# A change to a kernel

A Trainium2 kernel in raw Bass. Each change is traced through the code before it is run; then its result is given, and at the end why.

## The inputs

The reference program's inputs, by name, type and shape:

~~~text
x: float32 [64, 128, 256]
ctx_1024: float32 [64, 128, 256]
L0_attn_W_in: float32 [256, 1024]
L0_attn_conv_w: float32 [512, 1, 4]
L0_attn_conv_b: float32 [512]
L0_attn_W_x: float32 [512, 33]
L0_attn_A_log: float32 [512, 16]
L0_attn_D_skip: float32 [512]
L0_attn_W_out: float32 [512, 256]
L0_attn_gamma: float32 [256]
L0_attn_beta: float32 [256]
L0_xattn_Wq: float32 [256, 256]
L0_xattn_Wk: float32 [256, 256]
L0_xattn_Wv: float32 [256, 256]
L0_ffn_shared_gate: float32 [512, 256]
L0_ffn_shared_up: float32 [512, 256]
L0_ffn_shared_down: float32 [256, 512]
L0_ffn_gate_w: float32 [8, 256, 512]
L0_ffn_up_w: float32 [8, 256, 512]
L0_ffn_down_w: float32 [8, 512, 256]
L0_ffn_router_w: float32 [8, 256]
L0_ffn_routing_bias: float32 [8]
~~~

## The kernel

This version passes the check below. Parts that the changes do not touch are left out, as marked.

~~~python
from collections import namedtuple
from contextlib import ExitStack
import numpy as np
import concourse.bass as bass
from concourse import mybir
F32 = mybir.dt.float32
F32R = mybir.dt.float32r
BF16 = mybir.dt.bfloat16
I32 = mybir.dt.int32
U32 = mybir.dt.uint32
ALU = mybir.AluOpType
ACT = mybir.ActivationFunctionType
# ... lines 13 to 16 left out
EXPERTS, TOP_K, D_FF = 8, 2, 512
# ... lines 18 to 21 left out
GROUPS = SEQS // GS
PAIRS = GROUPS // 2
KM = D_MODEL // P
KI = D_INNER // P
# ... lines 26 to 28 left out
PART = 16
PARTS = SEQ_LEN // PART
ENDS = PARTS - 1
# ... lines 32 to 58 left out
def plan_part(name):
    names = list(PLAN_WIDTHS)
    first = sum(PLAN_WIDTHS[n] for n in names[:names.index(name)])
# ... lines 62 to 73 left out
    return np.concatenate([*token, TOKENS + p, p, owner_step], axis=1).astype(np.float32)
def const_cols(name):
    i = CONSTS.index(name)
    return slice(i * P, (i + 1) * P)
def allocators(nc, ctx, stage):
    return (lambda name, *a: ctx.enter_context(nc.sbuf_tensor(f"{stage}_{name}", *a)),
            lambda name, *a: ctx.enter_context(nc.psum_tensor(f"{stage}_{name}", *a)),
            lambda name: ctx.enter_context(nc.semaphore(f"{stage}_{name}")))
def clear_semaphores(nc):
# ... lines 83 to 96 stand in the diff
        return nc.alloc_sbuf_tensor_at(f"attention_{name}", shape, dtype, offset=SBUF_AT + int(kb * 1024)).ap()
    b = {"x1_first": at("x1_first", -7.75, [P, GS, D_MODEL]), "c_first": at("c_first", 80, [P, KM, GT]),
         "x1_T": at("x1_T", 64, [P, 2, KM, GT], F32R), "c_T": at("c_T", 72, [P, 2, KM, GT], F32R),
         "parts": at("parts", 80, [P, 4, GT]), "turned_qk": at("turned_qk", 88, [P, 2, 2, GT]),
         "x1": at("x1", 140, [P, GS, D_MODEL]), "c_raw": at("c_raw", 144, [P, KM, GT]),
         "v": at("v", 148, [P, GS, D_MODEL]), "ident": at("ident", 192.5, [P, P])}
    for i, name in enumerate(SHARED_TABLES):
        b[name] = at(name, 194.75 if name == "decay" else 158 + i / 2, [P, P])
    for name, kb, width in (("W_q", 128, D_MODEL), ("W_k", 132, D_MODEL), ("W_v", 136, D_MODEL),
                            ("shared_gate", 96, D_FF), ("shared_up", 104, D_FF)):
        b[name] = at(f"{name}_parts", kb, [P, 2, KM, width], F32R)
    b["router"] = at("router_parts", 204.25, [P, KM, 2, EXPERTS], F32R)
    for name, kb, width in (("W_q", 84, D_MODEL), ("W_k", 86, D_MODEL), ("W_v", 88, D_MODEL), ("shared_up", 160, D_FF),
                            ("router", 164, EXPERTS), ("shared_gate", 168, D_FF)):
        b[f"{name}_raw"] = at(f"{name}_raw", kb, [P, KM * width])
    return b
def attention_begin(nc, d, b, ps, sem):
    loaded = {n: sem(f"{n}_loaded") for n in ("x1_first", "c_first", "tables", "next", *SHARED_SPLIT)}
    w_high_ready = sem("w_high_ready")
    w_ready = sem("w_ready")
# ... lines 117 to 120 left out
    c_T_ready = sem("c_T_ready")
# ... lines 122 to 126 left out
    xpos_ready = sem("xpos_ready")
    ps_turn, ps_wide = ps[:, 0:2], ps[:, 2:4]
    ps_rows = ps[:, 5:7].rearrange("p a (b c) -> p (a b) c", b=2)
    SPLITS = len(SHARED_SPLIT)
    def parts_of(name):
        return b["router"].rearrange("p k w e -> p w k e") if name == "router" else b[name]
    def raw_of(name):
        return b[f"{name}_raw"].rearrange("p (k f) -> p k f", k=KM)
    def load_rows(sp):
        sp.dma_start(b["x1_first"], d["x1"][0]).then_inc(loaded["x1_first"], 16)
        sp.dma_start(b["c_first"], d["ctx_T"][0]).then_inc(loaded["c_first"], 16)
# ... lines 138 to 142 left out
    def load_next(sp):
        sp.dma_start(b["c_raw"], d["ctx_T"][1]).then_inc(loaded["next"], 16)
        sp.dma_start(b["x1"], d["x1"][1]).then_inc(loaded["next"], 16)
    def all_loaded(sp, nth):
        sp.wait_ge(loaded["next"], 32 * (nth + 1))
        sp.wait_ge(loaded["tables"], 16 * len(SHARED_TABLES) * (nth + 1))
    def high_of(act, name, nth):
        act.wait_ge(loaded[name], 16 * (nth + 1))
        nc.scalar.activation(parts_of(name)[:, 0], raw_of(name), ACT.Copy).then_inc(w_high_ready, 1)
    def round_x1(act, nth):
        for k in range(KM):
            act.wait_ge(x1_turned, 2 * KM * nth + k + 1)
            nc.scalar.activation(b["x1_T"][:, 0, k], ps_turn[:, k], ACT.Copy).then_inc(x1_high_ready, 1)
    def round_c(act, nth):
        act.wait_ge(loaded["c_first"], 16 * (nth + 1))
        nc.scalar.activation(b["c_T"][:, 0], b["c_first"], ACT.Copy).then_inc(c_high_ready, 1)
    def copy_v(act, nth):
        act.wait_ge(v_done, nth + 1)
        nc.scalar.activation(b["v"], ps_rows, ACT.Copy).then_inc(v_ready, 1)
    def low_of(dve, name, nth):
        dve.wait_ge(w_high_ready, SPLITS * nth + SHARED_SPLIT.index(name) + 1)
        nc.vector.tensor_tensor(parts_of(name)[:, 1], raw_of(name), parts_of(name)[:, 0].bitcast(F32),
                                ALU.subtract).then_inc(w_ready, 1)
    def rest_x1(dve, nth):
        for k in range(KM):
            dve.wait_ge(x1_high_ready, KM * nth + k + 1)
            nc.vector.tensor_tensor(b["x1_T"][:, 1, k], ps_turn[:, k], b["x1_T"][:, 0, k].bitcast(F32),
                                    ALU.subtract).then_inc(x1_T_ready, 1)
    def rest_c(dve, nth):
        dve.wait_ge(c_high_ready, nth + 1)
        nc.vector.tensor_tensor(b["c_T"][:, 1], b["c_first"], b["c_T"][:, 0].bitcast(F32), ALU.subtract
                                ).then_inc(c_T_ready, 1)
    def by_seq(row):
        return row.rearrange("p (s t) -> p s t", s=GS)
    def xpos_parts(dve, which, nth):
# ... lines 178 to 184 stand in the diff
        for i, half, table in ((0, 0, cos), (3, 0, sin), (1, 1, sin), (2, 1, cos)):
            dve.wait_ge(done, 2 * nth + half + 1)
            nc.vector.tensor_tensor(by_seq(b["parts"][:, i]), by_seq(ps_wide[:, half]),
# ... lines 188 to 193 stand in the diff
    def turn_rows(pe, nth, second):
        if second:
            pe.wait_ge(loaded["next"], 32 * (nth + 1))
            pe.wait_ge(q_done, 2 * (nth + 1))
        else:
            pe.wait_ge(loaded["x1_first"], 16 * (nth + 1))
        rows = b["x1"] if second else b["x1_first"]
        for k in range(KM):
            for s in range(GS):
                op = nc.tensor.transpose(ps_turn[:, k, s * P:(s + 1) * P], rows[:, s, k * P:(k + 1) * P], b["ident"])
            op.then_inc(x1_turned, 1)
    def project(pe, name, nth):
        pe.wait_ge(w_ready, SPLITS * nth + SHARED_SPLIT.index(name) + 1)
        if name == "W_q":
            pe.wait_ge(x1_T_ready, KM * (nth + 1))
        else:
            pe.wait_ge(c_T_ready, nth + 1)
        src, done = (b["x1_T"], q_done) if name == "W_q" else (b["c_T"], k_done)
        for half in range(2):
            if name == "W_k":
                pe.wait_ge(parts_ready, 8 * nth + 2 * half + 2)
# ... lines 215 to 218 left out
    def project_v(pe, nth):
        pe.wait_ge(w_ready, SPLITS * nth + SHARED_SPLIT.index("W_v") + 1)
        pe.wait_ge(c_T_ready, nth + 1)
        for s in range(GS):
            for n, (c_part, w_part, k) in enumerate(PASSES):
                op = nc.tensor.matmul(ps_rows[:, s], b["c_T"][:, c_part, k, s * P:(s + 1) * P], b["W_v"][:, w_part, k],
                                      start=(n == 0), stop=(n == len(PASSES) - 1))
        op.then_inc(v_done, 1)
    Begin = namedtuple("Begin", "load_rows load_weight load_tables load_next all_loaded high_of round_x1 round_c copy_v "
                                "low_of rest_x1 rest_c xpos_parts turn_parts turn_rows project project_v x1_T_ready "
                                "x1_turned v_ready parts_ready xpos_ready")
    return Begin(load_rows, load_weight, load_tables, load_next, all_loaded, high_of, round_x1, round_c, copy_v,
                 low_of, rest_x1, rest_c, xpos_parts, turn_parts, turn_rows, project, project_v, x1_T_ready,
                 x1_turned, v_ready, parts_ready, xpos_ready)
def mamba_scan(nc, d, ctx, ps, begin, b, before_stored):
    RING = 4
    PART = 4
    N = D_STATE
    sb, _, sem = allocators(nc, ctx, "mamba_scan")
# ... lines 238 to 268 left out
    c_loaded = [sem(f"c_loaded_{m}") for m in range(N // PART)]
# ... lines 270 to 280 left out
    y_ready = sem("y_ready")
    out_done = sem("out_done")
    sum_ready = sem("sum_ready")
# ... lines 284 to 292 left out
    def sync(sp, same):
        with sp.If(same == 0):
# ... lines 295 to 301 left out
            def body(pair, last):
                for u in range(2):
                    g = 2 * pair + u
                    sp.wait_ge(y_ready, KI * g)
                    sp.dma_start(delta[:, u], d["delta_groups"][g].partition_broadcast(P)).then_inc(delta_loaded[u], 16)
                    sp.dma_start(xc_T[:, u], d["xc_T"][g]).then_inc(xc_loaded[u], 16)
                    for m in range(N // PART):
                        rows = slice(m * PART, (m + 1) * PART)
                        sp.wait_ge(hC_ready, STEPS * g + (m + 1) * PART)
                        for dst, first, loaded in ((b_bc, 0, b_loaded), (c_bc, N, c_loaded)):
                            sp.dma_start(dst[:, rows], d["xp_rows"][first + m * PART:first + (m + 1) * PART, g]
                                         .partition_broadcast(P)).then_inc(loaded[m], 16)
                    sp.wait_ge(y_ready, KI * (g + 1))
                    sp.dma_start(gate_T[:], d["gate_T"][g]).then_inc(gate_loaded, 16)
                    sp.wait_ge(sum_ready, 2 * g)
# ... lines 317 to 321 left out
            for name in SHARED_SPLIT:
                begin.load_weight(sp, name)
            begin.load_tables(sp)
            begin.load_next(sp)
# ... lines 326 to 328 left out
    def gpsimd(pool, same):
        with pool.If(same == 0):
            pool.wait_ge(begin.xpos_ready, 4)
# ... lines 332 to 346 left out
                            pool.wait_ge(h_ready, STEPS * g + i + 1)
                            nc.gpsimd.tensor_tensor(dBx[:, i % RING, :, 1:], by_seq(dx[:, j % 2]), by_seq(b_bc[:, n]),
                                                    ALU.mult).then_inc(dBx_ready, 1)
                    pool.wait_ge(mean_ready, GS * (g + 1))
                    pool.sem_inc(pool_passed, 1)
                    nc.gpsimd.tensor_scalar(rstd[:], mean_var[:, :, 1], LN_EPS, None,
                                            ALU.add).then_inc(var_eps_ready, 1)
                    pool.wait_ge(var_eps_ready, g + 1)
                    nc.gpsimd.tensor_tensor(rstd[:], rstd[:], neg_half[:], ALU.pow).then_inc(rstd_ready, 1)
            in_pairs(pool, body)
            for which in range(2):
                begin.turn_parts(pool, which, 1)
    def scalar(act, same):
        with act.If(same == 0):
            act.wait_ge(begin.v_ready, 1)
            act.sem_inc(entered, 1)
            act.wait_ge(entered, 5)
            act.wait_ge(weights_loaded, 64)
            nc.scalar.activation(a_neg[:], a_log[:], ACT.Exp).then_inc(a_ready, 1)
            act.wait_ge(a_ready, 1)
            nc.scalar.activation(a_neg[:], a_neg[:], ACT.Copy, scale=-1.0).then_inc(a_ready, 1)
            act.wait_ge(a_ready, 2)
            act.wait_ge(zeroed, 3)
            def body(pair, last):
# ... lines 371 to 381 left out
            for name in SHARED_SPLIT:
                begin.high_of(act, name, 1)
            begin.round_c(act, 1)
            begin.round_x1(act, 1)
            begin.copy_v(act, 1)
    def vector(dve, same):
        with dve.If(same == 0):
# ... lines 389 to 393 left out
            dve.sem_inc(y_ready, KI)
            dve.wait_ge(weights_loaded, 64)
            def step_input(g, u, j, nth):
                if j == 0:
                    dve.wait_ge(delta_loaded[u], 16 * nth)
                    dve.wait_ge(xc_loaded[u], 16 * nth)
# ... lines 400 to 409 left out
            def times_c(g, i):
                n = i % N
                if i < N and n % PART == 0:
                    dve.wait_ge(c_loaded[n // PART], 16 * (g + 1))
# ... lines 414 to 417 left out
            def finish_chunk(g, u, j):
# ... lines 419 to 425 left out
                nc.vector.tensor_tensor(y_T[:, j], y_T[:, j], gate_T[:, j], ALU.mult).then_inc(y_ready, 1)
            def body(pair, last):
                for u in range(2):
# ... lines 429 to 442 left out
                    for s in range(0, GS, 2):
                        nc.vector.scalar_tensor_tensor(sum_rows[:, s:s + 2], x_rows[:, s:s + 2], 2.0, ps_out[:, s:s + 2],
                                                       ALU.mult, ALU.add).then_inc(sum_ready, 1)
                    for s in range(GS):
                        dve.wait_ge(sum_ready, 2 * g + s // 2 + 1)
# ... lines 448 to 459 left out
            for name in SHARED_SPLIT:
                begin.low_of(dve, name, 1)
            begin.rest_c(dve, 1)
            begin.rest_x1(dve, 1)
            for which in range(2):
                begin.xpos_parts(dve, which, 1)
    def tensor(pe, same):
        with pe.If(same == 0):
# ... lines 468 to 472 left out
            def body(pair, last):
                for u in range(2):
                    g = 2 * pair + u
                    for i in range(STEPS):
                        j, n = divmod(i, N)
                        if n == 0:
                            pe.wait_ge(y_ready, KI * (g + 1) + max(j - 1, 0))
# ... lines 480 to 482 left out
                    pe.wait_ge(sum_ready, 2 * g)
                    pe.wait_ge(y_ready, KI * (g + 2))
# ... lines 485 to 492 left out
            begin.project(pe, "W_q", 1)
            begin.project(pe, "W_k", 1)
# ... lines 495 to 500 left out
def mask_part(name):
    names = list(MASK_WIDTHS)
    first = sum(MASK_WIDTHS[n] for n in names[:names.index(name)])
    return slice(first, first + MASK_WIDTHS[name])
MASK_UPTO, MASK_AFTER, MASK_SAME, MASK_BLOCK, MASK_STEP, MASK_LATE, MASK_EARLY = (mask_part(n) for n in MASK_WIDTHS)
def front_masks():
    row, col = np.arange(P)[:, None], np.arange(P)[None, :]
    end = np.arange(ENDS)[None, :] * PART + PART - 1
    same = row // PART == col // PART
    late, early = np.repeat(row > end, D_STATE, axis=1), np.repeat(row <= end, D_STATE, axis=1)
# ... lines 511 to 514 left out
def decoder_front(nc, d, same_rows, ps, b, x1_stored):
    KB = 1024
    N, T = D_STATE, SEQ_LEN
    TERMS = 9
    with ExitStack() as ctx:
        _, _, sem = allocators(nc, ctx, "front")
# ... lines 521 to 533 left out
        after = at("after", 12, [P, 2, GS, T], F32R)
# ... lines 535 to 653 left out
        inner_c = sem("inner_c")
# ... lines 655 to 663 left out
        y_ready = sem("y_ready")
        out_done = sem("out_done")
        sum_ready = sem("sum_ready")
# ... lines 667 to 670 left out
        rstd_1_ready = sem("rstd_1_ready")
        shift_1_ready = sem("shift_1_ready")
        x1_ready = sem("x1_ready")
        delta_turned = sem("delta_turned")
        delta_rows_ready = sem("delta_rows_ready")
        delta_stored = sem("delta_stored")
        pe_passed = sem("pe_passed")
        act_passed = sem("act_passed")
        dve_passed = sem("dve_passed")
# ... lines 680 to 686 stand in the diff
        REPS = 16 * 2 * ENDS
        SOFT = 3 + TERMS + 4
        CONSTS = 4 + ENDS + 2
        def is_at(g, n):
            return isinstance(g, int) and g == n
        def early_group(g):
            return isinstance(g, int) and g < 2
        def there(g):
            return not isinstance(g, int) or 0 <= g < GROUPS
# ... lines 696 to 707 left out
        @block.sync
        def _(sp):
            for stored in (*gate_stored, *xc_stored, *xp_stored, *x1_stored):
# ... lines 711 to 777 left out
                for u in range(2):
                    sp.wait_ge(stored[u], each * PAIRS + 16)
            def step(k, u):
                if is_at(k, 1):
                    sp.wait_ge(delta_rows_ready, 1)
                    sp.dma_start(d["delta"].rearrange("(b t) -> b t", b=SEQS), delta_rows).then_inc(delta_stored, 16)
                if is_at(k, LAST_GROUP - 1):
                    sp.wait_ge(x1_stored[0], 32)
                    begin.load_rows(sp)
# ... lines 787 to 797 stand in the diff
                    load_reps(k + 3, 1 - u)
                if there(k) and there(k + 2):
                    sp.wait_ge(skip_added, KI * (k + 1))
                    load_xc(k + 2, u)
                if there(k + 1) and there(k + 3):
# ... lines 803 to 812 stand in the diff
                    sp.wait_ge(y_ready, KI * (k + 1))
                    load_gate(k + 2, u)
                if there(k - 1) and there(k + 1):
                    sp.wait_ge(sum_ready, 2 * k)
                    load_rows(k + 1, 1 - u)
            in_steps(sp, step)
            sp.wait_ge(delta_stored, 16)
            begin.all_loaded(sp, 0)
            sp.wait_ge(choice, CHOSEN)
            scan.sync(sp, sp.value_load(same_rows[0:1, 0:1], min_val=0, max_val=1))
        @block.gpsimd
        def _(pool):
# ... lines 825 to 859 left out
            def apply_gate(k, u, first):
                if first == 0:
                    pool.wait_ge(gate_loaded[u], loads(k, u))
                for j in (first, first + 1):
                    pool.wait_ge(skip_added, KI * k + j + 1)
                    nc.gpsimd.tensor_tensor(y_T[:, u, j], y_T[:, u, j], gate_in[:, u, j], ALU.mult).then_inc(y_ready, 1)
            def step(k, u):
# ... lines 867 to 886 left out
                    pool.wait_ge(rstd_1_ready, g + 1)
                    pool.wait_ge(neg_mean_1_ready, g + 1)
                    nc.gpsimd.tensor_tensor(shift_1, neg_mean_1, rstd_1, ALU.mult).then_inc(shift_1_ready, 1)
                if there(k):
                    apply_gate(k, u, 2)
                if there(k + 2):
                    scale_segment(k + 2)
                if is_at(k, LAST_GROUP + 1):
                    begin.turn_parts(pool, 0, 0)
                if is_at(k, LAST_GROUP + 2):
                    begin.turn_parts(pool, 1, 0)
            in_steps(pool, step)
            pool.wait_ge(choice, CHOSEN)
            scan.gpsimd(pool, pool.value_load(same_rows[0:1, 0:1], min_val=0, max_val=1))
        @block.scalar
        def _(act):
            def normalise(g, u):
                act.wait_ge(shift_ready, g + 1)
                if not early_group(g):
                    act.wait_ge(turned, g - 1)
                for s in range(GS):
                    nc.scalar.activation(x_norm[:, u, s], x_rows[:, u, s], ACT.Identity, scale=rstd[:, u, s:s + 1],
                                         bias=shift[:, u, s:s + 1]).then_inc(norm_ready, 1)
            def evacuate_turned(g):
# ... lines 911 to 1014 left out
            def step(k, u):
                if there(k + 1):
                    g, ug = k + 1, 1 - u
                    act.wait_ge(late_done, g + 1)
                    if not is_at(g, 0):
                        act.wait_ge(off_done, g)
                    nc.scalar.activation(late, seqs(ps_late), ACT.Exp, scale=a_col[:, 0:1]).then_inc(late_exp, 1)
                    act.wait_ge(early_done, g + 1)
                    nc.scalar.activation(early, seqs(ps_early), ACT.Exp, scale=a_col[:, 0:1]).then_inc(early_exp, 1)
                    if not early_group(g):
                        act.wait_ge(y_done, KI * (g - 1))
                    scale_x(g, ug, 0)
                if there(k + 2):
# ... lines 1028 to 1033 stand in the diff
                    act.wait_ge(x1_stored[u], loads(g, u))
                    for s in range(GS):
                        nc.scalar.activation(x1[:, u, s], sum_rows[:, s], ACT.Identity, scale=rstd_1[:, s:s + 1],
                                             bias=shift_1[:, s:s + 1]).then_inc(x1_ready, 1)
                if is_at(k, -2):
                    segments(0, most)
                if there(k + 2):
                    act.wait_ge(scaled, k + 3)
                    nc.scalar.activation(inner, inner, ACT.Exp).then_inc(inner_exp, 1)
                if is_at(k, -1):
                    segments(most, every)
# ... lines 1045 to 1062 stand in the diff
                act.wait_ge(segment_done, 1 if a == 0 else 2)
                nc.scalar.activation(segment[:, a:b].rearrange("p s t -> p (s t)"), ps_segment[:, a * PART:b * PART],
                                     ACT.Copy).then_inc(segment_ready, 1)
            in_steps(act, step)
            act.wait_ge(choice, CHOSEN)
            scan.scalar(act, act.value_load(same_rows[0:1, 0:1], min_val=0, max_val=1))
        @block.vector
        def _(dve):
            dve.sem_inc(tap_done, 2 * TAPS)
            def statistics(g, u):
# ... lines 1073 to 1174 left out
            def step(k, u):
# ... lines 1176 to 1180 left out
                if there(k - 2):
                    g = k - 2
                    for s in range(GS):
                        dve.wait_ge(sum_ready, 2 * g + s // 2 + 1)
                        nc.vector.bn_stats(stats_1[:, s], sum_rows[:, s]).then_inc(stats_1_ready, 1)
                    dve.wait_ge(stats_1_ready, GS * (g + 1))
                    dve.sem_inc(dve_passed, 1)
                    for s in range(GS):
                        nc.vector.bn_aggr(mean_1[:, s], stats_1[:, s]).then_inc(mean_1_ready, 1)
                if there(k):
                    add_skip(k, u, 2)
                if is_at(k, LAST_GROUP):
                    begin.low_of(dve, "W_q", 0)
# ... lines 1194 to 1203 stand in the diff
                    g, ug = k + 1, 1 - u
                    of_b = xp_rows[:, bass.ds(g * GS, GS), 0:N]
                    dve.wait_ge(inner_exp, g + 1)
                    dve.wait_ge(c_rep_loaded[ug], loads(g, ug, 16 * PARTS))
                    nc.vector.tensor_tensor(inner, inner, c_rep[:, ug], ALU.mult).then_inc(inner_c, 1)
                    dve.wait_ge(inner_c, g + 1)
                    nc.vector.tensor_tensor(inner, inner, of_b.unsqueeze(3).to_broadcast([P, GS, N, PART]),
                                            ALU.mult).then_inc(inner_cb, 1)
                    dve.wait_ge(inner_cb, g + 1)
# ... lines 1213 to 1222 left out
                if there(k - 1):
# ... lines 1224 to 1228 left out
                    for s in range(0, GS, 2):
                        out = ps_out_last if is_at(g, LAST_GROUP) else ps_out
                        nc.vector.scalar_tensor_tensor(sum_rows[:, s:s + 2], rows_in[:, ug, s:s + 2], 2.0,
                                                       out[:, s:s + 2], ALU.mult, ALU.add).then_inc(sum_ready, 1)
# ... lines 1233 to 1235 left out
        @block.tensor
        def _(pe):
# ... lines 1238 to 1305 left out
            def turn_x(g, u, first):
                if first == 0:
                    pe.wait_ge(xc_loaded[u], loads(g, u))
                for s in (first, first + 1):
                    if s >= 2:
                        pe.wait_ge(dx_ready, GS * g + s - 1)
                    elif not is_at(g, 0):
# ... lines 1313 to 1316 left out
            def apply(k, u, first):
# ... lines 1318 to 1320 left out
                for j in (first, first + 1):
                    if j >= 2:
                        pe.wait_ge(skip_added, KI * k + j - 1)
                    elif not is_at(k, 0):
# ... lines 1325 to 1336 left out
            def step(k, u):
# ... lines 1338 to 1343 left out
                if is_at(k, LAST_GROUP):
# ... lines 1345 to 1355 left out
                if is_at(k, LAST_GROUP + 1):
                    pe.wait_ge(skip_added, KI * GROUPS)
                    begin.project(pe, "W_q", 0)
                if there(k - 1):
                    g, ug = k - 1, 1 - u
                    out = ps_out_last if is_at(g, LAST_GROUP) else ps_out
                    if is_at(g, LAST_GROUP):
                        pe.wait_ge(begin.x1_T_ready, KM)
                    elif not is_at(g, 0):
                        pe.wait_ge(sum_ready, 2 * g)
                    pe.wait_ge(y_ready, KI * (g + 1))
# ... lines 1367 to 1396 left out
                if is_at(k, LAST_GROUP + 1):
                    begin.project(pe, "W_k", 0)
                    pe.wait_ge(sum_ready, 2 * LAST_GROUP)
                    pe.wait_ge(late_exp, GROUPS)
                    begin.project_v(pe, 0)
                    pe.wait_ge(sum_ready, 2 * GROUPS)
# ... lines 1403 to 1407 left out
ROW = D_MODEL + 16
# ... lines 1409 to 1416 left out
def decoder_back(nc, d, ps, b, x1_stored):
    KB = 1024
    with ExitStack() as ctx:
        _, _, sem = allocators(nc, ctx, "back")
# ... lines 1421 to 1424 left out
        x1_T, c_T, parts, turned_qk, x1_first, x1, c_raw, v, ident = (
            b[n] for n in ("x1_T", "c_T", "parts", "turned_qk", "x1_first", "x1", "c_raw", "v", "ident"))
        w_q, w_k, w_v, w_gate, w_up, router = (b[n] for n in ("W_q", "W_k", "W_v", "shared_gate", "shared_up", "router"))
# ... lines 1428 to 1437 left out
        before = at("before", 195.25, [P, P], BF16)
        ones = at("ones", 195.5, [P, P], BF16)
        pad = at("pad", 195.75, [P, ROW])
# ... lines 1441 to 1469 left out
        ends = at("ends", -5.5, [P, 3, GROUPS * EXPERTS])
# ... lines 1471 to 1491 left out
        end_in, end_more, end_sum = ([at(f"end_{name}_{n}", kb + 2 * n, [P, HALF, D_MODEL]) for n in range(3)]
# ... lines 1493 to 1515 left out
        c_loaded = sem("c_loaded")
# ... lines 1517 to 1521 left out
        pad_ready = sem("pad_ready")
# ... lines 1523 to 1527 left out
        c_T_ready = sem("c_T_ready")
# ... lines 1529 to 1536 left out
        xpos_ready = sem("xpos_ready")
# ... lines 1538 to 1540 left out
        sum_ready = sem("sum_ready")
# ... lines 1542 to 1585 left out
        y_ready = sem("y_ready")
# ... lines 1587 to 1596 left out
        half_stored = sem("half_stored")
        end_sum_ready = sem("end_sum_ready")
        end_loaded = [sem(f"end_loaded_{n}") for n in range(3)]
        end_stats_ready = sem("end_stats_ready")
        end_mean_ready = sem("end_mean_ready")
        end_eps_ready = sem("end_eps_ready")
        end_rstd_ready = sem("end_rstd_ready")
        end_bias_ready = sem("end_bias_ready")
        end_ready = sem("end_ready")
        end_stored = sem("end_stored")
# ... lines 1607 to 1613 stand in the diff
            step((0, 0), None)
            def body(pair, last):
                for u in range(2):
                    g = 2 * pair + u
                    step(None if last and u else (g + 1, 1 - u), (g, u))
            in_pairs(eng, body)
        def is_at(g, n):
            return isinstance(g, int) and g == n
        def early(g):
            return isinstance(g, int) and g < 2
# ... lines 1624 to 1662 left out
        @block.sync
        def _(sp):
            def load_chunk(c):
                of = d["gate_up_w"].rearrange("c p k f -> c p (k f)")
                sp.dma_start(raw[:, chunk_raw(c)].unsqueeze(1), of[bass.ds(c, 1)].rearrange("c p f -> p c f")
                             ).then_inc(raw_loaded[chunk_raw(c)], 16)
            sp.sem_inc(x1_loaded, 32)
            sp.sem_inc(c_loaded, 32)
            sp.dma_start(raw_before, d["consts"][:, const_cols("before")]).then_inc(tables_loaded, 16)
            sp.dma_start(plan[:, 0:PLAN_COLS - EXPERTS], d["plan"].partition_broadcast(P)).then_inc(tables_loaded, 16)
# ... lines 1673 to 1678 stand in the diff
            for name in ("acc", "more"):
                sp.dma_start(d[name][TOKENS:TOKENS + P], pad[:, 0:D_MODEL]).then_inc(pad_stored, 16)
            def load_chunks(*chunks):
                for c in chunks:
                    if c >= EARLY + 3:
                        sp.wait_ge(chunk_ready, c - 2)
                    load_chunk(c)
            def load_w_down(*experts):
                for e in experts:
# ... lines 1688 to 1691 left out
                    "p (h s) c -> p h s c", h=2)).then_inc(base_stored, 16)
            def step(attention, expert):
                if is_at(expert and expert[0], 0):
                    sp.wait_ge(const_ready, 5)
                    load_chunk(0)
                    load_chunks(EARLY + 1, EARLY + 2)
                if attention:
                    a = attention[0]
                    if is_at(a, 1):
# ... lines 1701 to 1708 stand in the diff
                                 ).then_inc(more_cleared, 16)
                if expert:
                    g = expert[0]
                    if is_at(g, GROUPS - 1):
                        sp.wait_ge(x2_ready, GS * GROUPS)
                        load_w_down(0, 1, 2, 3)
                        load_chunks(11, 12, 13, 14)
                        sp.wait_ge(scattered[0], 16 * TOP_K * GS * PAIRS)
                        load_w_down(5)
# ... lines 1718 to 1778 left out
        @block.gpsimd
        def _(pool):
            nc.gpsimd.memset(neg_half, -0.5).then_inc(half_ready, 1)
            pool.sem_inc(xpos_ready, 4)
# ... lines 1783 to 1789 left out
            def step(attention, expert):
                if attention:
                    a = attention[0]
                    for which in range(0 if is_at(a, 0) else 2):
                        pool.wait_ge(parts_ready, 8 * a + 4 * which + 4)
                        pool.wait_ge(scores_done, a)
                        for half, op in enumerate((ALU.subtract, ALU.add)):
                            nc.gpsimd.tensor_tensor(turned_qk[:, which, half], parts[:, 2 * half], parts[:, 2 * half + 1],
                                                    op).then_inc(xpos_ready, 1)
# ... lines 1799 to 1821 left out
            def add(i, r):
                pool.wait_ge(y_ready, i + 1)
# ... lines 1824 to 1853 left out
        @block.scalar
        def _(act):
# ... lines 1856 to 1866 left out
            def round_x1(a):
                for k in range(KM):
                    act.wait_ge(x1_turned, KM * a + k + 1)
                    nc.scalar.activation(x1_T[:, 0, k], ps_turn[:, k], ACT.Copy).then_inc(x1_high_ready, 1)
            def round_c(a):
                act.wait_ge(c_loaded, 16 * (a + 1))
                nc.scalar.activation(c_T[:, 0], c_raw, ACT.Copy).then_inc(c_high_ready, 1)
            def step(attention, expert):
# ... lines 1875 to 1885 left out
                if attention and not is_at(a, GROUPS - 1):
                    if is_at(a, 0):
                        round_x1(1)
                    act.wait_ge(k_done, 2 * (a + 1))
                    round_c(a + 1)
# ... lines 1891 to 1932 left out
                if attention and not (is_at(a, 0) or is_at(a, GROUPS - 1)):
                    round_x1(a + 1)
# ... lines 1935 to 1959 left out
            def half(f, r, last):
                if r == 3:
                    normalise_half(f)
            in_tiles(act, turn_x, up, turn_h, no_tile, half_after=half)
            normalise_half(HALVES - 4)
            for n in range(3):
                end_out_of(n)
        @block.vector
        def _(dve):
# ... lines 1969 to 1974 stand in the diff
            def chunk_low(c):
                dve.wait_ge(chunk_high_ready, c + 1)
                nc.vector.tensor_tensor(w_chunk[:, bass.ds(c, 1), 1], raw[:, chunk_raw(c)].unsqueeze(1),
                                        w_chunk[:, bass.ds(c, 1), 0].bitcast(F32), ALU.subtract
                                        ).then_inc(chunk_ready, 1)
            def w_down_low(e):
                dve.wait_ge(w_down_high_ready[e], 1)
                raw_down = w_down[:, e, 1].bitcast(F32)
                nc.vector.tensor_tensor(w_down[:, e, 1], raw_down, w_down[:, e, 0].bitcast(F32), ALU.subtract
# ... lines 1984 to 1989 left out
            def rest_c(a):
                dve.wait_ge(c_high_ready, a + 1)
                nc.vector.tensor_tensor(c_T[:, 1], c_raw, c_T[:, 0].bitcast(F32), ALU.subtract).then_inc(c_T_ready, 1)
            def xpos_parts(a, which):
                done, cos, sin = ((q_done, "q_cos", "q_sin"), (k_done, "k_cos", "k_sin"))[which]
                dve.wait_ge(xpos_ready, 4 * a + 2 * which)
# ... lines 1996 to 2005 left out
            def sum_rows_of(a):
# ... lines 2007 to 2009 left out
                for s in range(0, GS, 2):
                    nc.vector.tensor_tensor(sum_rows[:, s:s + 2], rows[:, s:s + 2], ps_rows[:, s:s + 2],
                                            ALU.add).then_inc(sum_ready, 1)
            def stats_of(a):
                for s in range(GS):
                    dve.wait_ge(sum_ready, 2 * a + s // 2 + 1)
# ... lines 2016 to 2092 left out
            def expert_out(g, u):
# ... lines 2094 to 2096 left out
                elif not is_at(g, 0):
# ... lines 2098 to 2102 left out
            def plan_tiles():
# ... lines 2104 to 2112 left out
                at_ends = ends[:, 0].rearrange("p (g e) -> p g e", g=GROUPS)
                end_steps = ends[:, 2].rearrange("p (g e) -> p g e", g=GROUPS)
# ... lines 2115 to 2120 left out
                then(nc.vector.tensor_tensor_scan(ends[:, 0], plan[:, PLAN_ONES], opened.rearrange("p g e -> p (g e)"), 0.0,
# ... lines 2122 to 2125 left out
                then(nc.vector.tensor_tensor(ends[:, 1, 0:P - 1], first_rows[:, 1:], first_rows[:, 0:P - 1], ALU.subtract))
                then(nc.vector.memset(ends[:, 1, P - 1:], 0.0))
# ... lines 2128 to 2138 left out
            def name_tiles():
# ... lines 2140 to 2142 left out
                dve.wait_ge(tiles_placed, 2)
                nc.vector.scalar_tensor_tensor(row_low, ps_plan[:, 2], run[:, GROUPS, 0:1], row_at, ALU.add,
                                               ALU.min).then_inc(tiles_placed, 1)
                dve.wait_ge(tiles_placed, 3)
                nc.vector.tensor_scalar(row_first, row_low[0:1], -float(P), 0.0, ALU.add, ALU.max
                                        ).then_inc(tiles_placed, 1)
                nc.vector.tensor_tensor(skipped, row_at, row_low, ALU.subtract).then_inc(tiles_placed, 1)
                dve.wait_ge(tiles_placed, 5)
                nc.vector.scalar_tensor_tensor(spare, skipped, columns[:, 2 * GS + 1:2 * GS + 2],
# ... lines 2152 to 2158 stand in the diff
                dve.wait_ge(pad_ready, 1)
                dve.wait_ge(const_ready, 5)
                nc.vector.tensor_copy(pad[:, TOKEN_COL:TOKEN_COL + 1], columns[:, 2 * GS:2 * GS + 1]
                                      ).then_inc(pad_ready, 1)
            def step(attention, expert):
                if attention:
                    a, ua = attention
                if expert:
                    g, u = expert
                if is_at(attention and a, 0):
                    rest_x1(1)
                elif attention:
# ... lines 2171 to 2178 left out
                elif expert:
# ... lines 2180 to 2187 left out
                        chunk_low(10)
                        pick(g, u)
                    hidden(g, 0)
                if expert:
                    if not attention:
                        place_rows(g, u)
                        plan_tiles()
                    hidden(g, 1)
                    if not attention:
# ... lines 2197 to 2202 stand in the diff
                    chunk_low(EARLY)
                if expert:
                    hidden(g, 2)
                    if not attention:
                        place_tiles()
                if attention:
                    sum_rows_of(a)
                if expert:
                    hidden(g, 3)
# ... lines 2212 to 2214 left out
                    if not attention:
                        name_tiles()
                        chunk_low(12)
                        chunk_low(13)
                        w_down_low(0)
                        w_down_low(1)
                        chunk_low(14)
                last = is_at(attention and a, GROUPS - 1)
                if expert and attention:
# ... lines 2224 to 2232 stand in the diff
                if expert and attention:
                    place_rows(g, u)
                if attention and not last:
                    normalize(a, ua)
                if expert and not attention:
                    chunk_low(15)
                    for e in (5, 4, 7):
                        w_down_low(e)
            in_steps(dve, step)
# ... lines 2242 to 2268 left out
            def down(i, r):
# ... lines 2270 to 2273 left out
                nc.vector.tensor_scalar(y[:, r % 2], ps_y[:, 0:D_MODEL], w_row[:, r:r + 1], None,
                                        ALU.mult).then_inc(y_ready, 1)
# ... lines 2276 to 2326 left out
        @block.tensor
        def _(pe):
# ... lines 2329 to 2346 left out
            def query_and_value(a):
# ... lines 2348 to 2353 left out
                if is_at(a, 1):
                    pe.wait_ge(sum_ready, 2)
                else:
                    pe.wait_ge(base_ready, 2 * (a - 1))
                pe.wait_ge(c_T_ready, a + 1)
# ... lines 2359 to 2365 left out
            def score(a, g):
                pe.wait_ge(xpos_ready, 4 * (a + 1))
# ... lines 2368 to 2382 left out
            def route(g):
# ... lines 2384 to 2389 left out
                for x_part in (1, 0):
                    for k in range(KM):
                        op = nc.tensor.matmul(ps_small[0:2 * EXPERTS], router[:, k].rearrange("p w e -> p (w e)"),
# ... lines 2393 to 2420 left out
            def down(g, ahead, first):
                if is_at(g, 0):
                    pe.wait_ge(w_down_s_loaded, 16)
                if first == 0:
                    pe.wait_ge(h_ready, KF * g + KF - 1)
                    pe.wait_ge(sum_ready, 2 * (g + 1 + ahead))
# ... lines 2427 to 2484 left out
            def turn_ends():
                pe.wait_ge(planned, PLANNED)
                for q in range(3):
                    op = nc.tensor.transpose(ps_coef[:, q], ends[:, q], ident)
# ... lines 2489 to 2532 left out
            def down_tile(i, r):
# ... lines 2534 to 2537 left out
                else:
                    pe.wait_ge(y_ready, i)
# ... lines 2540 to 2544 left out
def launch_args(inputs):
# ... lines 2546 to 2549 left out
    return {
        "x": a["x"], "consts": shape_constants(), "plan": plan_table(), "columns": row_columns(),
        "ctx_T": np.ascontiguousarray(a["ctx_1024"].reshape(GROUPS, GT, KM, P).transpose(0, 3, 2, 1)),
# ... lines 2553 to 2556 left out
        "W_q": chunks(a["L0_xattn_Wq"][:, halves]), "W_k": chunks(a["L0_xattn_Wk"][:, halves]),
        "W_v": chunks(a["L0_xattn_Wv"]), "router": chunks(a["L0_ffn_router_w"].T), "router_bias": a["L0_ffn_routing_bias"],
        "shared_gate": chunks(a["L0_ffn_shared_gate"].T), "shared_up": chunks(a["L0_ffn_shared_up"].T),
        "shared_down": chunks(a["L0_ffn_shared_down"].T),
        "gate_up_w": np.stack([chunks(w) for pair in zip(a["L0_ffn_gate_w"], a["L0_ffn_up_w"]) for w in pair]),
# ... lines 2562 to 2589 left out
def program(nc, t):
# ... lines 2591 to 2594 left out
    with ExitStack() as ctx:
        sb, ps, sem = allocators(nc, ctx, "block")
        same_rows = sb("same_rows", [1, 1], I32)
        x1_stored = [sem(f"x1_stored_{u}") for u in range(2)]
        banks = ps("banks", [P, 8, 512], F32)
        b = attention_buffers(nc)
        decoder_front(nc, d, same_rows, banks, b, x1_stored)
        clear_semaphores(nc)
        decoder_back(nc, d, banks, b, x1_stored)
# ... lines 2604 to 2614 left out
~~~

## The check

Each version is built for the chip and then run in the instruction-level simulator with its race detector on. The run must end, and the outputs must be finite and agree with the reference within bounds. A version can fail by a data race, a semaphore race, a deadlock, NaN or inf, wrong values, a read of memory that it has not written, or a refusal by the build. The simulator fills memory that was never written with NaN and refuses most reads of bytes that still belong to an earlier tile.

## Change 1, to the kernel above

~~~diff
--- before.py
+++ after.py
@@ -83,14 +83,17 @@
     ids = sorted(nc.released_uncleared_semaphores)
     starts = [i for i in ids if i - 1 not in ids]
     ends = [i + 1 for i in ids if i + 1 not in ids]
-    for start, end in zip(starts, ends):
-        nc.all_engine_barrier(sems_to_clear=range(start, end))
+    with nc.Block(no_gpsimd_drain=True) as block:
+        @block.vector
+        def _(dve):
+            for start, end in zip(starts, ends):
+                dve.sem_clear(range(start, end))
 def in_pairs(eng, body, count=PAIRS):
     body(0, False)
     with eng.Fori(1, count - 1) as pair:
         body(pair, False)
     body(count - 1, True)
-SHARED_SPLIT = ["W_q", "W_k", "shared_gate", "router", "shared_up", "W_v"]
+SHARED_SPLIT = ["W_q", "W_k", "shared_gate", "router", "W_v", "shared_up"]
 SHARED_TABLES = ["q_cos", "q_sin", "k_cos", "k_sin", "decay"]
 def attention_buffers(nc):
     def at(name, kb, shape, dtype=F32):
@@ -178,7 +181,7 @@
         done, cos, sin = ((q_done, "q_cos", "q_sin"), (k_done, "k_cos", "k_sin"))[which]
         if which == 0:
             dve.wait_ge(loaded["tables"], 16 * len(SHARED_TABLES) * (nth + 1))
-            dve.wait_ge(w_ready, SPLITS * (nth + 1))
+            dve.wait_ge(w_ready, SPLITS * nth + SHARED_SPLIT.index("W_k") + 1)
             dve.wait_ge(c_T_ready, nth + 1)
         else:
             dve.wait_ge(xpos_ready, 4 * nth + 2)
@@ -188,6 +191,8 @@
                                     b[table].unsqueeze(1).to_broadcast([P, GS, P]), ALU.mult).then_inc(parts_ready, 1)
     def turn_parts(pool, which, nth):
         pool.wait_ge(parts_ready, 8 * nth + 4 * which + 4)
+        if which == 0:
+            pool.wait_ge(w_ready, SPLITS * nth + SHARED_SPLIT.index("W_v") + 1)
         for half, op in enumerate((ALU.subtract, ALU.add)):
             nc.gpsimd.tensor_tensor(b["turned_qk"][:, which, half], b["parts"][:, 2 * half], b["parts"][:, 2 * half + 1],
                                     op).then_inc(xpos_ready, 1)
@@ -680,7 +685,7 @@
         pool_passed = sem("pool_passed")
         begin = attention_begin(nc, d, b, ps, sem)
         scan = mamba_scan(nc, d, ctx, ps, begin, b, [(stored, 16 * (PAIRS + 1)) for stored in x1_stored])
-        block = ctx.enter_context(nc.Block())
+        block = ctx.enter_context(nc.Block(no_gpsimd_drain=True))
         CHOSEN = 6
         LAST_GROUP = GROUPS - 1
         TAPS = D_CONV - 1
@@ -787,11 +792,15 @@
                     for name in ("W_q", "W_k", "W_v"):
                         begin.load_weight(sp, name)
                     begin.load_tables(sp)
-                if is_at(k, LAST_GROUP + 1):
+                if is_at(k, LAST_GROUP):
                     sp.wait_ge(off_done, GROUPS)
-                    sp.wait_ge(x1_stored[1], 32)
                     for name in ("shared_gate", "router", "shared_up"):
                         begin.load_weight(sp, name)
+                if is_at(k, LAST_GROUP + 1):
+                    sp.wait_ge(y_ready, KI * GROUPS)
+                    sp.wait_ge(sum_ready, 2 * LAST_GROUP)
+                    sp.wait_ge(x1_stored[1], 32)
+                    begin.load_next(sp)
                 if there(k + 1) and there(k + 3):
                     sp.wait_ge(late_ready, k + 2)
                     sp.wait_ge(early_ready, k + 2)
@@ -803,10 +812,6 @@
                     sp.wait_ge(inner_c, k + 2)
                     load_c(k + 3, 1 - u)
                 if there(k - 2):
-                    if is_at(k, LAST_GROUP + 2):
-                        sp.wait_ge(y_ready, KI * GROUPS)
-                        sp.wait_ge(sum_ready, 2 * LAST_GROUP)
-                        begin.load_next(sp)
                     sp.wait_ge(x1_ready, GS * (k - 1))
                     sp.dma_start(d["x1"][k - 2], x1[:, u]).then_inc(x1_stored[u], 16)
                 if there(k) and there(k + 2):
@@ -1028,6 +1033,17 @@
                     sums_of(k + 2)
                 if there(k + 1):
                     scale_x(g, ug, 2)
+                if is_at(k, LAST_GROUP):
+                    act.wait_ge(y_ready, KI * LAST_GROUP)
+                    begin.high_of(act, "W_q", 0)
+                    begin.high_of(act, "W_k", 0)
+                    begin.round_c(act, 0)
+                    act.wait_ge(inner_c, GROUPS)
+                    begin.round_x1(act, 0)
+                if is_at(k, LAST_GROUP + 1):
+                    act.wait_ge(y_ready, KI * GROUPS)
+                    begin.high_of(act, "W_v", 0)
+                    begin.high_of(act, "shared_up", 0)
                 if there(k - 2):
                     g = k - 2
                     act.wait_ge(shift_1_ready, g + 1)
@@ -1045,18 +1061,8 @@
                     act.wait_ge(delta_turned, 1)
                     nc.scalar.activation(delta_rows, ps_delta, ACT.Copy).then_inc(delta_rows_ready, 1)
                 if is_at(k, LAST_GROUP):
-                    act.wait_ge(y_ready, KI * LAST_GROUP)
-                    begin.high_of(act, "W_q", 0)
-                    begin.high_of(act, "W_k", 0)
-                    begin.round_c(act, 0)
-                    act.wait_ge(inner_c, GROUPS)
-                    begin.round_x1(act, 0)
                     begin.high_of(act, "shared_gate", 0)
                     begin.high_of(act, "router", 0)
-                if is_at(k, LAST_GROUP + 1):
-                    begin.high_of(act, "shared_up", 0)
-                    act.wait_ge(y_ready, KI * GROUPS)
-                    begin.high_of(act, "W_v", 0)
                 if is_at(k, LAST_GROUP + 2):
                     begin.copy_v(act, 0)
             def segments(a, b):
@@ -1194,10 +1200,12 @@
                     begin.low_of(dve, "W_k", 0)
                     begin.rest_x1(dve, 0)
                     begin.rest_c(dve, 0)
+                    begin.low_of(dve, "shared_gate", 0)
+                    begin.low_of(dve, "router", 0)
                 if is_at(k, LAST_GROUP + 1):
-                    for name in ("shared_gate", "router", "shared_up", "W_v"):
-                        begin.low_of(dve, name, 0)
+                    begin.low_of(dve, "W_v", 0)
                     begin.xpos_parts(dve, 0, 0)
+                    begin.low_of(dve, "shared_up", 0)
                 if is_at(k, LAST_GROUP + 2):
                     begin.xpos_parts(dve, 1, 0)
                 if there(k + 1):
@@ -1607,7 +1615,7 @@
         pe_passed = sem("pe_passed")
         dve_passed = sem("dve_passed")
         pool_passed = sem("pool_passed")
-        block = ctx.enter_context(nc.Block())
+        block = ctx.enter_context(nc.Block(no_gpsimd_drain=True))
         PICKS, PLACES, TABLES = 16, 5, 4
         PLANNED, COEF, PLACED = 11, 2, 6
         def in_steps(eng, step):
@@ -1673,6 +1681,8 @@
             sp.dma_start(plan[:, PLAN_BIAS], d["router_bias"].partition_broadcast(P)).then_inc(tables_loaded, 16)
             sp.dma_start(columns, d["columns"]).then_inc(tables_loaded, 16)
             sp.dma_start(w_down_s, d["shared_down"]).then_inc(w_down_s_loaded, 16)
+            sp.wait_ge(c_T_ready, 2)
+            sp.dma_start(c_raw, d["ctx_T"][2]).then_inc(c_loaded, 16)
             sp.wait_ge(pad_ready, 2)
             for e in range(EXPERTS):
                 sp.dma_start(d["sorted"][e * REGION:e * REGION + P], pad).then_inc(pad_stored, 16)
@@ -1701,8 +1711,9 @@
                         for stored in x1_stored:
                             sp.wait_ge(stored, 16 * (PAIRS + 1))
                     if not (is_at(a, 0) or is_at(a, GROUPS - 1)):
-                        sp.wait_ge(c_T_ready, a + 1)
-                        sp.dma_start(c_raw, d["ctx_T"][a + 1]).then_inc(c_loaded, 16)
+                        if not is_at(a, 1):
+                            sp.wait_ge(c_T_ready, a + 1)
+                            sp.dma_start(c_raw, d["ctx_T"][a + 1]).then_inc(c_loaded, 16)
                         sp.wait_ge(sum_ready, 2 * (a + 1))
                         sp.dma_start(x1, d["x1"][a + 1]).then_inc(x1_loaded, 16)
                     sp.dma_start(d["more_rows"][a], pad[:, 0:D_MODEL].unsqueeze(1).to_broadcast([P, GS, D_MODEL])
@@ -1969,6 +1980,7 @@
             dve.sem_inc(parts_ready, 8)
             dve.sem_inc(x1_T_ready, KM)
             dve.sem_inc(c_T_ready, 1)
+            nc.vector.memset(pad, 0.0).then_inc(pad_ready, 1)
             nc.vector.memset(ones, 1.0).then_inc(const_ready, 1)
             nc.vector.memset(chosen[:, GS], 0.0).then_inc(const_ready, 1)
             nc.vector.memset(x2[:, :, :, TOKEN_COL + 1:], 0.0).then_inc(const_ready, 1)
@@ -2152,7 +2164,6 @@
                                                columns[:, 2 * GS:2 * GS + 1].to_broadcast([P, SLOT_TILES]), ALU.is_gt,
                                                ALU.mult).then_inc(tiles_placed, 1)
             def constants():
-                nc.vector.memset(pad, 0.0).then_inc(pad_ready, 1)
                 dve.wait_ge(tables_loaded, 16 * TABLES)
                 nc.vector.tensor_copy(before, raw_before).then_inc(const_ready, 1)
                 nc.vector.tensor_copy(run[:, 0], plan[:, PLAN_RUN]).then_inc(const_ready, 1)
@@ -2197,6 +2208,8 @@
                         chunk_low(11)
                 if attention:
                     decay_scores(a)
+                if is_at(attention and a, 0):
+                    constants()
                 if expert and attention and u:
                     chunk_low((g - 1) // 2)
                 if is_at(expert and g, GROUPS - 2):
@@ -2224,9 +2237,7 @@
                     pick(g, u)
                 if last:
                     normalize(a, ua)
-                elif is_at(attention and a, 0):
-                    constants()
-                elif attention:
+                elif attention and not is_at(a, 0):
                     rest_x1(a + 1)
                 if expert:
                     expert_out(g, u)
~~~

### Trace

1. Hunks in order.
- `clear_semaphores`: a Block whose vector engine runs `sem_clear` replaces the barrier that cleared.
- `SHARED_SPLIT`: `W_v` becomes fifth, `shared_up` sixth.
- `xpos_parts(0)` waits `w_ready` for `W_k` only; `turn_parts(0)` waits for `W_v`.
- Front and back Blocks take `no_gpsimd_drain=True`.
- Front sync: the shared loads move from step LAST+1 to LAST; `load_next` moves from LAST+2 to LAST+1.
- Front scalar: the `W_q`/`W_k`/`c`/`x1` rounding goes before the `x1` normalise; `W_v` and `shared_up` do too, behind `y_ready`.
- Front vector: low parts of `shared_gate` and `router` move to LAST; `shared_up` goes after `xpos_parts(0)`.
- Back sync: `c_raw` for group 2 is loaded in the prologue, skipped at a=1.
- Back vector: `pad` memset goes first; `constants()` moves after `decay_scores(0)`.

2. Clearing. Could a clear meet a late increment from the front? Vector issues it in a new Block after the front Block has exited, and `decoder_back` opens after that Block exits. If Block exits still join the engines, the clear lies between two joins. The last Pool increments, `xpos_ready` 3 and 4 from `turn_parts(1, 0)`, have no printed wait outside the scan branch, so they rest on that join. The builder's join code is not printed, and the Trainium skill does not say what the flag removes. This stays a residual risk, also for the builder's record of cleared ids.

3. Split order against counts. Scalar for nth=0 emits `W_q`, `W_k` (1, 2), `shared_gate`, `router` (3, 4), then `W_v`, `shared_up` (5, 6). Vector's low parts emit the same order. `low_of` waits index+1, namely 1 to 6, and `project_v` waits `w_ready` 5. The scan pass for nth=1 loops over the list, giving 7 to 12, and `project_v` waits 11. Everything counts out.

4. Overlaps behind the weakened wait. Taking P=128, GS=4, D_MODEL=256: `parts` is [P,4,512] fp32, 8 KiB at 80 to 88. Beneath it lie `c_first` 80 to 84, `W_q_raw` 84 to 86 and `W_k_raw` 86 to 88. `w_ready` 2 plus `c_T_ready` covers all three, because each low part waits for the scalar high part first. `turned_qk` is 88 to 96, over `W_v_raw` 88 to 90. Does Pool overwrite it too early? `pool.wait_ge(w_ready, ... index("W_v") + 1)` is 5 at nth=0 and 11 at nth=1, so both readers are finished. `which == 1` follows on the same Pool stream, whose sequencer has passed that wait. `shared_up_raw` at 160 to 164 touches neither buffer.

5. Nobody printed now waits for `w_ready` 6 in the nth=0 pass. Its reader `low_of("shared_up", 0)` precedes `xpos_parts(1)` on Vector, whose queue is strict FIFO by the Trainium skill's PSUM page. FIFO issue alone does not give completion, but the `parts_ready` chain leads to `xpos_ready` 4, waited on scan entry, and the raw reload happens only after the whole scan. Nth=1 `w_ready` waits are 7 or more and so include the sixth increment.

6. Front sync, `load_next` at LAST+1. It reads `d["x1"][1]`; the semaphores appear to start at 16, so `wait_ge(x1_stored[1], 32)` means group 1 is stored. That wait moved along with its reader. The destinations are `x1` 140 to 144 and `c_raw` 144 to 148, guarded by the same `y_ready` and `sum_ready` values as before. The lost one is `x1_ready` of GS*LAST from the step before. Could a front buffer read by the normalise of LAST-1 lie there? `sum_rows`, `rstd_1` and `shift_1` have a single slot and serve group LAST afterwards, so the old placement, ahead of `x1_ready` for LAST, would already clash with them. They cannot be there.

7. Shared loads at LAST. The `off_done` GROUPS wait goes with them; the dropped `x1_stored[1]` 32 guards DRAM group 1, which these loads do not read. Lost in passing is `x1_ready` GS*(LAST-1), covered by the same single-slot argument. The front layout is left out, so occupants of 160 to 172 cannot be listed.

8. Is there a cycle at LAST? Vector waits for `w_high_ready` 4 before its `sum_rows` of LAST-1. Scalar produces 3 and 4 after normalising LAST-2, which needs `shift_1_ready`; Vector's `mean_1` for LAST-2 comes earlier in the same step. Scalar also needs `loaded["shared_gate"]`, issued after `off_done`; no printed line makes the last off product wait for sums of LAST-1. Scalar's `round_x1` needs `x1_turned`, whose rows were loaded in sync step LAST-1, and `inner_c` GROUPS from Vector step LAST-1. PE's output product for LAST-1 waits `sum_ready` 2*(LAST-1), already there. No cycle shows.

9. Step LAST+1. Scalar waits `y_ready` KI*GROUPS before normalising LAST-1. Pool reaches that count in step LAST through `apply_gate(k, u, 2)`, fed by Vector's `add_skip(k, u, 2)`, which stands before the low parts. Vector then needs `w_high_ready` 5, which Scalar gives before the normalise. Pool's `turn_parts(0, 0)` needs `parts_ready` 4 and `w_ready` 5, both from Vector without Pool's help in step LAST+1; PE's `W_q` needs `w_ready` 1 and `skip_added`. Progress continues.

10. Low part of `shared_gate` writes 100 to 104 earlier. By then Vector has passed `add_skip` for all of LAST, so PE's apply reads are over. Whether gated `y_T` lies there cannot be formed from the printed lines. The `shared_up` high part gained the `y_ready` wait.

11. Back `c_raw`. `c_T_ready` starts at 1; `rest_c(1)` makes it 2 after `c_high_ready`, so both readers of `c_raw` are finished when sync loads group 2. `c_loaded` goes 32 to 48, matching `round_c(2)`, which waits 48. At a=1 (an integer in the peeled first pair) the load is skipped; a=2 waits 3 and loads group 3; the loop has symbolic a and is unchanged; the last is excluded. Exactly one load per group.

12. Sync now stalls on `c_T_ready` 2 before `pad_ready` 2. Does `rest_c(1)` need a later sync DMA? `round_c(1)` needs `k_done` 2 and the preset `c_loaded` 32, while tables, columns and `w_down_s` are issued earlier. None of the printed waits of step a=0 depends on the pad stores.

13. `constants()`. It waits `tables_loaded` 64: four DMAs, all before the new stall. `pad_ready` 1 comes from the memset at the head of Vector, `const_ready` 3+2=5, then `pad_ready` 2. `pad` spans 195.75 to about 196.8 KiB, clear of `ones` ending there and of `decay` 194.75 to 195.25. All operands are Vector on SBUF, legal.

14. Weighing. No fault is certain in the printed lines. The riskiest new access is Pool's `turned_qk` write over `W_v_raw`, closed by the new `w_ready` wait in `turn_parts`. The remaining doubts are the clear Block with undrained Pool, and unseen front occupants near 100 and 160. The forecast is a pass, with a race around the clear as the likeliest alternative.

Verdict before the run: it passes the check (chance of passing: 71 in 100).

### Result

The version failed with a semaphore race.

~~~text
SemaphoreRace: DVE (I-11313) clears semaphore 218:front_xpos_ready from 4 to 0 but is not ordered after these increments of it, which may then land after it:
  Pool (I-1476) (incremented it to 3)
  Pool (I-1477) (incremented it to 4)
~~~

## Trying a fix

Step 2 left this open: semaphore 218, `front_xpos_ready`, is cleared from 4 by DVE (I-11313), while Pool's I-1476 and I-1477 come from `turn_parts(pool, 1, 0)`. A completion wait there also covers counts 7 and 8 in the scan branch.

~~~diff
--- before.py
+++ after.py
@@ -197,4 +197,6 @@
             nc.gpsimd.tensor_tensor(b["turned_qk"][:, which, half], b["parts"][:, 2 * half], b["parts"][:, 2 * half + 1],
                                     op).then_inc(xpos_ready, 1)
+        if which == 1:
+            pool.wait_ge(xpos_ready, 4 * nth + 4)
     def turn_rows(pe, nth, second):
         if second:
~~~

Pool now passes count 4, or 8 after the scan, before it reaches the Block's end, so its completed increments precede the clear if the exit still joins Pool's sequencer. The same wait completes `turned_qk` before the back section presets its own `xpos_ready`. Four increments per pass make the counts exact, and Pool waits only on its own issued work, so no cycle arises. The unseen join and another fault hidden behind this one remain as risks. Chance of passing: 82 in 100.

The patched version passed the check.

The run confirms that the completion wait in `turn_parts` orders the late increments before the clear; it was not run on a chip. The patch cures the fault and keeps `no_gpsimd_drain=True`. Pool gives up going on to `choice` while its last turns are in flight, and the older wait for 4 at scan entry becomes redundant. The ends of the two Pool streams would have served too. That the first pass and the scan each need the wait was not tested alone.

## Why change 1 failed

A clear must be ordered after every earlier increment of its semaphore, as the message shows for these two. The passing kernel likely got this from the Pool drain of `nc.Block()`. The change also replaced the barrier that cleared, and neither was tested alone.

A chip could be harmed, though not run. The Trainium skill's PSUM page says the sequencer waits for dispatch, not completion; its GPSIMD page says completion gates only what waits on the semaphore. A late increment would leave a cleared semaphore nonzero. The back presets `pool.sem_inc(xpos_ready, 4)`, so its first scores likely read `turned_qk` unguarded.

The trace in hindsight. Step 2 failed. It found exactly increments 3 and 4 and saw no wait outside the scan branch, then let "they rest on that join" stand as a residual risk although the diff writes `no_gpsimd_drain=True` on that very Block. A join of sequencers orders issue, not completion of Pool instructions. Step 14 then ranked this below a pass.

Step 5 holds for the raw reload it discusses, which happens only in the scan branch. Step 14's remaining doubt about front occupants near 100 and 160 did not show as a failure, and the patched version keeps those placements.

To carry over. When a change drops the Pool drain at a Block's end, list Pool's last instructions on every branch and require that their completion, by a wait on their increments on some engine or by a drain of Pool, is ordered before the semaphores are cleared or their outputs used.
